# A change to a kernel

A Trainium2 kernel in raw Bass. Each change is traced through the code before it is run; then its result is given, and at the end why.

## The inputs

From the reference program:

~~~python
kernel_name = 'mk_conv_seq_d2_conv_nhwc512_r2_5fb94e'
~~~

The reference program's inputs, by name, type and shape:

~~~text
x: float32 [4, 32, 32, 256]
L0_conv_ln_g: float32 [256]
L0_conv_ln_b: float32 [256]
L0_conv_wq: float32 [256, 256]
L0_conv_bq: float32 [256]
L0_conv_wv: float32 [256, 256]
L0_conv_bv: float32 [256]
L0_conv_dw_w: float32 [256, 1, 7, 7]
L0_conv_dw_b: float32 [256]
L0_conv_pw_w: float32 [2, 256, 1, 1]
L0_conv_mq_w: float32 [256, 256]
L0_conv_mq_b: float32 [256]
L0_conv_mk_w: float32 [256, 256]
L0_conv_mk_b: float32 [256]
L0_conv_mv_w: float32 [256, 256]
L0_conv_mv_b: float32 [256]
L0_conv_mo_w: float32 [256, 256]
L0_conv_mo_b: float32 [256]
L0_conv_mlp_w: float32 [256, 256]
L0_conv_mlp_b: float32 [256]
L1_conv_w_theta: float32 [256, 32]
L1_conv_b_theta: float32 [32]
L1_conv_w_phi: float32 [256, 32]
L1_conv_b_phi: float32 [32]
L1_conv_w_g: float32 [256, 128]
L1_conv_b_g: float32 [128]
L1_conv_w_o: float32 [128, 256]
L1_conv_b_o: float32 [256]
L1_conv_sigma: float32 []
~~~

## The kernel

This version passes the check below. Parts that the changes do not touch are left out, as marked.

~~~python
from contextlib import ExitStack
import numpy as np
import concourse.bass as bass
from concourse import mybir
F32 = mybir.dt.float32
F32R = mybir.dt.float32r
I32 = mybir.dt.int32
ALU = mybir.AluOpType
ACT = mybir.ActivationFunctionType
AX = mybir.AxisListType
P = 128
B, H, W, C = 4, 32, 32, 256
HW = H * W
NT = HW // P
CB = C // P
R, KS = 2, 7
HG_, WG_ = H // R, W // R
S_ = HG_ * WG_
NH = 8
HD = C // NH
HQ = P // HD
NHG = NH // HQ
NJ = HW // C
# ... lines 24 to 27 left out
HALF = HW // 2
# ... lines 29 to 32 left out
K_ID = 0
# ... lines 34 to 48 left out
    def __init__(self, sem, per, unit=1):
        self.sem, self.per, self.unit = sem, per, unit
    def at(self, b, n):
        assert 1 <= n <= self.per
        return (b * self.per + n) * self.unit
# ... lines 54 to 56 left out
        self.empty, self.full, self.done = earlier, earlier + 1, earlier + 1
class Ring:
    def __init__(self, tiles, filled, drained, order):
        self.order = order
# ... lines 61 to 71 left out
    at = UNITS * b + s - back
# ... lines 73 to 80 left out
def in_front(b, s, stage):
    slots_of = FRONT_SLOTS_OF_1 if b == 0 else FRONT_SLOTS
    return b + 1 < B and slots_of.get(stage) == s
# ... lines 84 to 103 stand in the diff
            order += [("mlp", m, 0, jp) for jp in range(2)] * post
        if s == 2 and b:
            order += [("vh", b)] * cur
# ... lines 107 to 149 left out
    order = []
    for b, s in slots():
        for half in range(2):
# ... lines 153 to 158 left out
    order = []
# ... lines 160 to 167 left out
def build(nc, a, out):
# ... lines 169 to 172 left out
    with ctx:
        def sb(name, shape, dt=F32):
            return ctx.enter_context(nc.sbuf_tensor(name, shape, dt))
        def sem(name):
            return ctx.enter_context(nc.semaphore(name))
        consts = sb("consts", [P, K_M32])
        ident = consts[:, K_ID:K_ID + P]
        refs = consts[:, K_REF:K_REF + 4]
        wq = sb("wq", [P, CB, C])
# ... lines 182 to 184 left out
        mo = sb("mo", [P, CB, C])
        mlp = sb("mlp", [P, CB, C])
        w_tp = sb("w_tp", [P, CB, 4 * C8])
        w_g = sb("w_g", [P, CB, C2])
        w_o = sb("w_o", [P, C])
# ... lines 190 to 196 stand in the diff
        bq_c, bv_c = cols[:, 0, 0:2], cols[:, 0, 2:4]
        mqb_c, mkb_c = cols[:, 1, 4:6], cols[:, 1, 6:8]
# ... lines 199 to 202 left out
        bqh_c, bkh_c = cols[:, 0, 22:24], cols[:, 0, 24:26]
        conv_w = sb("conv_w", [P, 8, TAPS, TAPS, 32])
# ... lines 205 to 210 stand in the diff
        corners = sb("corners", [P, 2, 2, 2 * C])
        qpad = sb("qpad", [P, 4, PLANE, PLANE])
# ... lines 213 to 223 left out
        k_parts = cstack[:, 0].rearrange("p k r x -> p (k r x)")[:, 0:2 * NHG * S_].rearrange(
# ... lines 225 to 228 left out
        k_st = sb("k_st", [P, 2, HQ, NHG, S_], F32R)
        q_st = sb("q_st", [P, NH, HW], F32R)
        vh = sb("vh", [P, 2, C])
# ... lines 232 to 235 left out
        att = sb("att", [P, NHG, HW])
# ... lines 237 to 242 left out
        zt = sb("zt", [P, CB, HW])
        th_st = sb("th_st", [P, HW], F32R)
        ph_st = sb("ph_st", [P, S_], F32R)
# ... lines 246 to 256 left out
        m32 = tmp[:, 3328:3328 + 32]
        t_mq = zt[:, 0, 0:512].rearrange("p (t c) -> p t c", t=2)
# ... lines 259 to 264 stand in the diff
        qpad1 = att[:].rearrange("p g s -> p (g s)")[:, 0:4 * PLANE * PLANE].rearrange(
            "p (q r x) -> p q r x", q=4, r=PLANE)
        ps_s = ctx.enter_context(nc.psum_tensor("ps_s", [P, 4, S_], F32))
        ps_t = ctx.enter_context(nc.psum_tensor("ps_t", [P, 4, S_], F32))
# ... lines 269 to 277 left out
        def signal(name, per, unit=1):
            return Signal(sem(name), per, unit)
# ... lines 280 to 283 left out
        minus_rows = sem("minus_rows")
        P_EPS, P_ROWS, P_TAPS, P_QPAD, P_QPAD1, P_ONES, P_CONV, P_BV = 1, 2, 3, 4, 5, 6, 11, 13
        D_ORDERS, D_COLS, D_BIAS, D_ALL = 2, 3, 5, 6
# ... lines 287 to 294 stand in the diff
        ln1_dev = signal("ln1_dev", 1)
        ln1_scaled = signal("ln1_scaled", NT)
        xln_ready = signal("xln_ready", NT)
        conv_in = [signal(f"conv_in{cb}", 4, 16) for cb in range(CB)]
        conv_done = signal("conv_gelu", 1)
        pos_step = signal("pos_step", 5)
        row_done = signal("row_done", 2)
        ramp_step = signal("ramp_step", 6)
# ... lines 303 to 309 stand in the diff
        max_hi = signal("max_hi", UNITS)
        max_in = [signal(f"max_in{k}", UNITS, 16) for k in range(2)]
        den_log = signal("den_log", UNITS)
        rden_done = signal("rden_done", UNITS)
        ln2_stat = signal("ln2_stat", NT)
        ln2_aggr = signal("ln2_aggr", NT)
# ... lines 316 to 327 left out
        class Loads:
            def __init__(self, name):
                self.sem, self.pairs = sem(name), []
            def add(self, dst, src):
# ... lines 332 to 334 left out
            def add_to_all_rows(self, dst, src):
                self.add(dst, src.rearrange("(a c) -> a c", a=1).broadcast_to([P, C]))
            def start(self, eng):
                for dst, src in self.pairs:
                    eng.dma_start(dst, src).then_inc(self.sem, 16)
            def wait(self, eng):
                eng.wait_ge(self.sem, 16 * len(self.pairs))
        for_q, for_norm, for_image, for_conv, for_taps, for_fused, for_keys, for_rest = [
# ... lines 343 to 350 left out
        for at, name in ((0, "bq"), (2, "bv"), (4, "mq_b"), (6, "mk_b"), (8, "ln_g"), (10, "ln_b"), (12, "dw_b")):
# ... lines 352 to 363 left out
        for_keys.add_matrix(t_mk, a["L0_conv_mk_w"])
# ... lines 365 to 371 stand in the diff
            for_rest.add_matrix(w_tp[:, :, row * C8:(row + 1) * C8], a["L1_conv_w_theta"])
        for_rest.add_matrix(w_tp[:, :, 3 * C8:4 * C8], a["L1_conv_w_phi"])
        for_rest.add_matrix(w_g[:], a["L1_conv_w_g"])
        for_rest.add(w_o[:], a["L1_conv_w_o"])
# ... lines 376 to 396 left out
        def over_rows(row, n):
            return row[:].rearrange("p (a c) -> p a c", a=1).broadcast_to([P, n, C])
# ... lines 399 to 405 left out
        def _(sp):
            def load_a(b):
                if b:
                    sp.wait_ge(xln_ready.sem, xln_ready.at(b - 1, NT))
                rows = x_rows[b].rearrange("(t p) c -> p t c", p=P)
                for half in range(2):
                    sp.dma_start(xa[:, half * NJ:(half + 1) * NJ], rows[:, half * NJ:(half + 1) * NJ]
                                 ).then_inc(xa_in[half].sem, 16)
# ... lines 414 to 428 left out
            def behind_max_row(b, u):
                sp.wait_ge(max_in[u % 2].sem, max_in[u % 2].at(b, 2 * (u // 2) + 2))
            def stack_conv(b, cb):
                for jp in range(2):
                    k = dense.use("qimg", b, cb, jp)
                    sp.wait_ge(k.drained, k.done)
# ... lines 435 to 437 left out
                if b:
                    k = dense.use("conv", b - 1, cb)
                    sp.wait_ge(k.filled, k.full)
                    if cb == 0:
                        for hg in range(NHG):
                            sp.wait_ge(k_in[hg].sem, k_in[hg].at(b - 1, 3))
                stack_planes(sp, b, cb, range(4))
            def stack_q(b, half, groups=range(NHG)):
                for hg in groups:
                    k = dense.use("qh", b, half, hg)
                    sp.wait_ge(k.drained, k.done)
                if b:
                    k = t_ring.use("t", b - 1, 4 * half + 3, 1)
                    sp.wait_ge(k.filled, k.full)
                for hg in groups:
                    for row, part in enumerate((0, 1, 0)):
                        sp.dma_start(
                            q_st[32 * row:32 * row + 32, hg * HQ:(hg + 1) * HQ, half * HALF:(half + 1) * HALF].bitcast(F32),
                            q_parts_tile(b, half)[:, part, hg, :].bitcast(F32)).then_inc(q_in[half][hg].sem, 16)
            def stack_k(b):
                k = dense.use("kh", b)
# ... lines 459 to 465 stand in the diff
                                     k_parts[:, part, hg, :].bitcast(F32)).then_inc(k_in[hg].sem, 16)
            def store(b):
                rows = out_rows[b].rearrange("(k p j) c -> p k j c", k=2, j=NJ)
                for cb in range(2):
                    for jp in range(2):
                        k = dense.use("o", b, cb, jp)
                        sp.wait_ge(k.drained, k.done)
                    sp.dma_start(rows[:, cb], z[b % 2][:, cb]).then_inc(out_stored.sem, 16)
            def slot(b, s):
                n, mm = b + 1, b - 2
                cur, front, fin = b < B, n < B, 0 <= mm < B
# ... lines 477 to 484 left out
                if b == B - 1:
# ... lines 486 to 488 left out
                    if s == 3:
                        behind_max_row(b, 2)
                        sp.wait_ge(out_stored.sem, out_stored.at(b - 2, 2))
# ... lines 492 to 501 left out
                if in_front(b, s, "kh"):
                    stack_k(n)
            load_a(0)
# ... lines 505 to 520 stand in the diff
            store(B - 2)
            store(B - 1)
            sp.wait_ge(out_stored.sem, out_stored.at(B - 1, 2))
        @block.tensor
        def _(pe):
            def turn_weights(w, ps):
                for nt in range(2):
# ... lines 528 to 533 stand in the diff
                        ins = pe.matmul(ps[:, kt, :], wt[:, nt, kt * P:(kt + 1) * P], m[:, nt, :],
                                        start=nt == 0, stop=nt == 1)
# ... lines 536 to 542 left out
            def setup_queries():
                for_fused.wait(pe)
# ... lines 545 to 556 left out
            def setup_values():
                for_keys.wait(pe)
# ... lines 559 to 570 left out
                ins.then_inc(ring.use(*key).filled, 1)
# ... lines 572 to 579 stand in the diff
                    for jj in range(2):
                        for kt in range(2):
                            t = 4 * jp + 2 * jj + kt
                            ins = pe.matmul(ps[:, jj, :], xln_tile(b)[:, t, cb * P:(cb + 1) * P], wq[:, kt, :],
                                            start=kt == 0, stop=kt == 1)
                    close_bank(ins, dense, "qimg", b, cb, jp)
# ... lines 586 to 607 left out
            def queries(b, half, groups=range(NHG)):
                for hg in groups:
                    ps = open_bank(dense, "qh", b, half, hg)
                    for kt in range(2):
                        ins = pe.matmul(ps[:].rearrange("p a s -> p (a s)"), w_qh[:, kt, hg * P:(hg + 1) * P],
                                        xln_tile(b)[:, kt:NT:2, half * P:(half + 1) * P], start=kt == 0, stop=kt == 1)
                    close_bank(ins, dense, "qh", b, half, hg)
# ... lines 615 to 660 left out
            def values_mixed(b, u):
                hg, _ = unit_at(u)
# ... lines 663 to 677 left out
            def project(b, cb, jp):
                ps = open_bank(dense, "z", b, cb, jp)
                if jp == 0:
                    read_by(v_ring, "v", b, 4 * cb + 3)
# ... lines 682 to 689 stand in the diff
                    ps = open_bank(dense, "znt", b, cb, kt)
                    if kt == 0:
                        pe.wait_ge(zn_done.sem, zn_done.at(b, (cb + 1) * NJ))
                    for j in range(NJ):
# ... lines 694 to 777 left out
            def slot(b, s):
                n, m, mm = b + 1, b - 1, b - 2
                cur, post, fin = b < B, 0 <= m < B, 0 <= mm < B
# ... lines 781 to 794 left out
                if s == 0 and fin:
# ... lines 796 to 802 stand in the diff
                    mix1(mm, 1)
                if s == 0 and cur:
# ... lines 805 to 812 stand in the diff
                    value_rows(b)
# ... lines 814 to 855 left out
                if in_front(b, s, "kh"):
                    keys(n)
                if s == 6 and post:
                    scores1(m, 1)
# ... lines 860 to 871 stand in the diff
            setup_vectors()
# ... lines 873 to 879 left out
            queries(0, 0, [0])
# ... lines 881 to 890 stand in the diff
                values(m, UNITS - 3)
# ... lines 892 to 921 left out
                mix1(m, 0)
# ... lines 923 to 929 stand in the diff
        def await_bank(eng, ring, *key):
# ... lines 931 to 936 left out
        def _(act):
# ... lines 938 to 946 left out
            def row_deviation(b):
                with_exp()
                act.wait_ge(ln1_aggr.sem, ln1_aggr.at(b, NT))
                act.activation(rs1[:], mv1[:, :, 1], ACT.Ln, bias=eps[:]).then_inc(ln1_log.sem, 1)
                act.wait_ge(ln1_log.sem, ln1_log.at(b, 1))
                act.activation(rs1[:], rs1[:], ACT.Exp, scale=-0.5).then_inc(ln1_dev.sem, 1)
            def residual_deviation(b, cb):
                with_exp()
                rows = slice(cb * NJ, (cb + 1) * NJ)
                act.wait_ge(ln2_aggr.sem, ln2_aggr.at(b, (cb + 1) * NJ))
                act.activation(rs2[:, rows], mv2[:, rows, 1], ACT.Ln, bias=eps[:]).then_inc(ln2_log.sem, 1)
                act.wait_ge(ln2_log.sem, ln2_log.at(b, cb + 1))
                act.activation(rs2[:, rows], rs2[:, rows], ACT.Exp, scale=-0.5).then_inc(ln2_dev.sem, 1)
            def conv_gelu(b, cb):
                with_gelu()
                if cb == conv_halves(b)[0]:
                    k = dense.use("conv", b, cb)
                    act.wait_ge(k.drained, k.done)
                    act.activation(gel[:, cb, :], gel[:, cb, :], ACT.Gelu).then_inc(conv_done.sem, 1)
                else:
                    ps = await_bank(act, dense, "conv", b, cb)
                    drain(act.activation(gel[:, cb, :], ps[:, 0, :], ACT.Gelu, bias=dwb_c[:, cb:cb + 1]),
                          dense, "conv", b, cb)
            def offset_tanh(b):
                with_gelu()
                ps = await_bank(act, dense, "off", b)
                drain(act.activation(pos[:], ps[:, 0, 0:4], ACT.Tanh), dense, "off", b)
            def query_hi(b, half):
                if half and b:
                    last = [(q_in[0][hg], b) for hg in range(NHG)]
                elif b == 1:
                    last = [(q_in[0][hg], 0) for hg in range(NHG)]
                else:
                    last = [(q_in[1][hg], b - 1) for hg in range(NHG)] if b else []
                for hg in range(NHG):
                    if last:
                        parts, of = last[hg]
                        act.wait_ge(parts.sem, parts.at(of, 3))
                    ps = await_bank(act, dense, "qh", b, half, hg)
                    act.activation(q_parts_tile(b, half)[:, 0, hg, :], ps[:].rearrange("p a s -> p (a s)"),
                                   ACT.Identity, bias=bqh_c[:, hg:hg + 1]).then_inc(q_hi_done.sem, 1)
# ... lines 988 to 995 stand in the diff
                if n >= 2:
                    act.wait_ge(max_in[n % 2].sem, 32 * (n // 2))
                act.activation(mx_t[0:HQ, u % 2, :], ps[0:HQ, 0, :], ACT.Copy).then_inc(max_hi.sem, 1)
            def exps(b, u, pr):
# ... lines 1000 to 1003 left out
                drain(act.activation(prob[:, u % 2, 2 * pr:2 * pr + 2].rearrange("p h m s -> p (h m) s"), ps_t[:],
                                     ACT.Exp), t_ring, "t", b, u, pr)
            def denominators(b, u):
                with_exp()
                await_bank(act, v_ring, "v", b, u)
                if UNITS * b + u:
                    k = v_ring.use("v", *divmod(UNITS * b + u - 1, UNITS))
                    act.wait_ge(k.drained, k.done)
# ... lines 1012 to 1014 left out
            def norm_turned(b, cb):
                for kt in range(CB):
                    ps = await_bank(act, dense, "znt", b, cb, kt)
                    drain(act.activation(turned_tile(b)[:, kt, cb * HALF:(cb + 1) * HALF], ps[:].rearrange("p a s -> p (a s)"),
# ... lines 1019 to 1035 left out
            def phi_hi(b):
                act.wait_ge(ph_pooled.sem, ph_pooled.at(b, 2))
                for row in range(3):
                    act.activation(ph_st[row * C8:(row + 1) * C8], ph_pool, ACT.Identity,
                                   bias=bph_c[2 * C8:3 * C8]).then_inc(ph_step.sem, 1)
# ... lines 1041 to 1050 left out
            def exps1(b, lh):
                with_exp()
                ps = await_bank(act, ring_of_t1(b, lh), "t1", b, lh)
                drain(act.activation(turned_tile(b)[:, :, lh * HALF:(lh + 1) * HALF],
                                     ps[:].rearrange("p (m a) s -> p m (a s)", m=2), ACT.Exp),
                      ring_of_t1(b, lh), "t1", b, lh)
            def slot(b, s):
# ... lines 1058 to 1073 left out
                if s == 6 and post:
                    theta_hi(m, 1)
# ... lines 1076 to 1082 stand in the diff
                if unit_of(b, s, 3):
                    denominators(*unit_of(b, s, 3))
                if in_front(b, s, "qh1") and b == 0:
                    query_hi(n, 1)
# ... lines 1087 to 1137 left out
            def setup_queries():
                act.wait_ge(setup_pe, 1)
                setup_copy(t_wqt, ps_s[:, 0:2, :])
                for_fused.wait(act)
                heads_inside(t_mqp, t_mq)
            def setup_weights():
                act.wait_ge(setup_pe, 2)
                setup_copy(t_wvt, ps_s[:, 2:4, :])
                for_keys.wait(act)
                heads_inside(t_mkp, t_mk)
                act.wait_ge(setup_pe, 3)
                setup_copy(w_qh[:], ps_t[:, 0:2, :])
            def setup_values():
                act.wait_ge(setup_pe, 6)
# ... lines 1152 to 1159 stand in the diff
            row_deviation(0)
            setup_queries()
            for_keys.start(act)
            for cb in range(CB):
                for jp in range(2):
                    k = dense.use("qimg", 0, cb, jp)
                    act.wait_ge(k.drained, k.done)
# ... lines 1167 to 1169 left out
            conv_gelu(0, 0)
            conv_gelu(0, 1)
# ... lines 1172 to 1189 stand in the diff
                for_conv.wait(dve)
                setup_copy(vec_rows[:, 1, :].rearrange("r (d h) -> r d h", h=HQ),
# ... lines 1192 to 1197 left out
            def setup_bias():
                dve.wait_ge(setup_pe, 5)
                dve.wait_ge(setup_dve, D_COLS)
                dve.tensor_tensor(bqh_c, ps_v[:, 1, 0:2], mqb_c, ALU.add).then_inc(setup_dve, 1)
                dve.tensor_tensor(bkh_c, ps_v[:, 1, 2:4], mkb_c, ALU.add).then_inc(setup_dve, 1)
            def setup_values():
# ... lines 1204 to 1216 stand in the diff
                    if t % NJ == 0:
                        dve.wait_ge(xa_in[t // NJ].sem, xa_in[t // NJ].at(b, 1))
                    dve.bn_stats(st1[:, t, :], xa[:, t, :]).then_inc(ln1_stat.sem, 1)
                if NT - 1 not in tiles:
                    return
                dve.wait_ge(ln1_stat.sem, ln1_stat.at(b, NT))
                for t in range(NT):
                    dve.bn_aggr(mv1[:, t, :], st1[:, t, :]).then_inc(ln1_aggr.sem, 1)
            def row_scale(b, tiles):
                if 0 in tiles:
                    dve.wait_ge(ln1_aggr.sem, ln1_aggr.at(b, NT))
                for t in tiles:
                    dve.scalar_tensor_tensor(xa[:, t, :], xa[:, t, :], mv1[:, t, 0:1], lng_all[:], ALU.subtract,
                                             ALU.mult).then_inc(ln1_scaled.sem, 1)
            def row_shift(b, tiles):
                dve.wait_ge(ln1_dev.sem, ln1_dev.at(b, 1))
                if b >= 2 and 0 in tiles:
                    for hg in range(NHG):
                        await_bank(dve, dense, "qh", 0 if b == 2 else b - 1, 1, hg)
                for t in tiles:
                    dve.wait_ge(ln1_scaled.sem, ln1_scaled.at(b, t + 1))
                    dve.scalar_tensor_tensor(xln_tile(b)[:, t, :], xa[:, t, :], rs1[:, t:t + 1], lnb_all[:],
                                             ALU.mult, ALU.add).then_inc(xln_ready.sem, 1)
# ... lines 1240 to 1252 stand in the diff
                            qpad_tile(b, cb)[:, q::2, 8 * jp + 2:8 * jp + 10, 2:2 + W // 2],
                            ps[:].rearrange("p a (r q x u) -> p q u (a r) x", q=2, u=2, x=W // 2)[:, q],
                            bq_all[:].rearrange("p a (r q x u) -> p q u (a r) x", q=2, u=2, x=W // 2)[:, q], ALU.add)
                    drain(ins, dense, "qimg", b, cb, jp)
            def query_lo(b, half, groups=range(NHG)):
                for hg in groups:
                    ps = await_bank(dve, dense, "qh", b, half, hg)
                    dve.wait_ge(q_hi_done.sem, q_hi_done.at(b, 2 * half + hg + 1))
                    parts = q_parts_tile(b, half)
                    drain(dve.scalar_tensor_tensor(parts[:, 1, hg, :], ps[:].rearrange("p a s -> p (a s)"),
                                                   bqh_c[:, hg:hg + 1], parts[:, 0, hg, :].bitcast(F32),
                                                   ALU.add, ALU.subtract), dense, "qh", b, half, hg)
            def conv_out(b, cb):
                ps = await_bank(dve, dense, "conv", b, cb)
                drain(dve.tensor_scalar(gel[:, cb, :], ps[:, 0, :], dwb_c[:, cb:cb + 1], None, ALU.add),
                      dense, "conv", b, cb)
            def positions(b):
                k = dense.use("off", b)
                dve.wait_ge(k.drained, k.done)
                dve.scalar_tensor_tensor(pos[:], pos[:], POS_SCALE, refs, ALU.mult, ALU.add).then_inc(pos_step.sem, 1)
                dve.wait_ge(pos_step.sem, pos_step.at(b, 1))
                dve.tensor_scalar(base[:], pos[:], -0.5, 0.0, ALU.add, ALU.max).then_inc(pos_step.sem, 1)
                dve.wait_ge(pos_step.sem, pos_step.at(b, 2))
                dve.tensor_scalar(base[:], base[:], float(W - 2), ROUND, ALU.min, ALU.add).then_inc(pos_step.sem, 1)
# ... lines 1277 to 1285 left out
            def corner_weights(b):
                dve.tensor_tensor(ramps[:, 0, :], pos[:], base[:], ALU.subtract).then_inc(ramp_step.sem, 1)
                dve.scalar_tensor_tensor(ramps[:, 1, :], base[:], 1.0, pos[:], ALU.add, ALU.subtract
                                         ).then_inc(ramp_step.sem, 1)
                dve.wait_ge(ramp_step.sem, ramp_step.at(b, 2))
                flat = ramps[:].rearrange("p c k -> p (c k)")
                dve.tensor_scalar(falling[:], flat, -1.0, 1.0, ALU.mult, ALU.add).then_inc(ramp_step.sem, 1)
                dve.wait_ge(ramp_step.sem, ramp_step.at(b, 3))
                dve.scalar_tensor_tensor(falling[:], flat, 1.0, falling[:], ALU.add, ALU.min).then_inc(ramp_step.sem, 1)
                dve.wait_ge(ramp_step.sem, ramp_step.at(b, 4))
                dve.tensor_scalar(flat, falling[:], 0.0, None, ALU.max).then_inc(ramp_step.sem, 1)
                dve.wait_ge(ramp_step.sem, ramp_step.at(b, 5))
                by_axis = ramps[:].rearrange("p c (s o) -> p o c s", o=2)
                down = by_axis[:, 0].rearrange("p (c a) s -> p c a s", a=1).broadcast_to([P, 2, 2, 2])
                across = by_axis[:, 1].rearrange("p (a c) s -> p a c s", a=1).broadcast_to([P, 2, 2, 2])
                dve.tensor_tensor(corner_w[:], down, across, ALU.mult).then_inc(ramp_step.sem, 1)
            def sampled(b):
                for st in range(2):
                    dve.wait_ge(corners_in[st].sem, corners_in[st].at(b, 2))
                    if st == 0:
                        dve.wait_ge(ramp_step.sem, ramp_step.at(b, 6))
                    for n in range(4):
                        below, right = divmod(n, 2)
                        corner = corners[:, st, below, right * C:(right + 1) * C]
                        weight = corner_w[:, below, right, st:st + 1]
                        if n == 0:
                            ins = dve.tensor_scalar(samp[:, st, :], corner, weight, None, ALU.mult)
                        else:
                            dve.wait_ge(samp_step.sem, samp_step.at(b, 4 * st + n))
                            ins = dve.scalar_tensor_tensor(samp[:, st, :], corner, weight, samp[:, st, :], ALU.mult,
                                                           ALU.add)
# ... lines 1317 to 1326 stand in the diff
                drain(dve.tensor_tensor(vh[:], ps[:], over_rows(bvh_all, 2), ALU.add), dense, "vh", b)
# ... lines 1328 to 1337 left out
            def normalise(b, u):
                hg, c0 = unit_at(u)
                dve.wait_ge(rden_done.sem, rden_done.at(b, u + 1))
                if b == 0 and u == 0:
# ... lines 1342 to 1348 stand in the diff
                    drain(dve.tensor_tensor(part, ps[:], part, ALU.add), dense, "z", b, cb, jp)
                    k = dense.use("z", b, cb, jp)
                    dve.wait_ge(k.drained, k.done)
# ... lines 1352 to 1356 left out
                for n in range(first, last):
                    dve.bn_aggr(mv2[:, n, :], st2[:, n - first, :]).then_inc(ln2_aggr.sem, 1)
# ... lines 1359 to 1368 left out
            def outputs(b, cb, parts=range(2)):
                for jp in parts:
                    k = dense.use("mlp", b, cb, jp)
                    part = z[b % 2][:, cb, 2 * jp:2 * jp + 2, :]
                    dve.wait_ge(k.drained, k.done)
                    dve.tensor_tensor(part, part, norm_tile(b, cb)[:, 2 * jp:2 * jp + 2, :], ALU.add).then_inc(y_done.sem, 1)
# ... lines 1375 to 1379 left out
            def theta_phi(b, lh):
# ... lines 1381 to 1384 left out
                part = th_st[mid_rows, n].rearrange("p (j q) -> p j q", j=NJ)
# ... lines 1386 to 1390 left out
            def phi_lo(b):
                dve.wait_ge(ph_pooled.sem, ph_pooled.at(b, 2))
                dve.wait_ge(ph_step.sem, ph_step.at(b, 3))
                lo = ph_st[2 * C8:3 * C8]
# ... lines 1395 to 1407 left out
            def result_rows(b, cb, parts=range(2)):
                for jp in parts:
                    ps = await_bank(dve, dense, "o", b, cb, jp)
                    for jj in range(2):
                        j = 2 * jp + jj
                        n = cb * NJ + j
                        part = z[b % 2][:, cb, j, :]
# ... lines 1415 to 1419 left out
            def result_weights(b):
# ... lines 1421 to 1423 left out
                dve.wait_ge(k.drained, k.done)
# ... lines 1425 to 1428 left out
            def slot(b, s):
                n, m, mm = b + 1, b - 1, b - 2
                cur, front, post, fin = b < B, n < B, 0 <= m < B, 0 <= mm < B
                if unit_of(b, s, 1):
                    maxima_lo(*unit_of(b, s, 1))
                if in_front(b, s, "qh1") and b:
# ... lines 1435 to 1440 stand in the diff
                    row_shift(n, range(NJ, NT))
                if s == 2 and b == 0:
                    row_stats(n + 1)
                if s == 2 and in_front(b, 1, "qimg1"):
                    q_image(n, 1)
# ... lines 1446 to 1463 stand in the diff
                    residual(m, 1)
# ... lines 1465 to 1475 left out
                if in_front(b, s, "qh1") and b == 0:
                    query_lo(n, 1)
                if in_front(b, s, "conv0") and b == 0:
# ... lines 1479 to 1508 stand in the diff
            def tail(m):
# ... lines 1510 to 1535 left out
            for_norm.wait(dve)
# ... lines 1537 to 1539 left out
            for_image.wait(dve)
            dve.wait_ge(setup_pool, P_QPAD1)
            q_image(0, 0)
# ... lines 1543 to 1552 stand in the diff
            setup_bias()
# ... lines 1554 to 1575 stand in the diff
                    if part == 0:
                        pool.wait_ge(max_hi.sem, max_hi.at(b, u + 1))
                    else:
                        k = dense.use("mxt", b, u)
                        pool.wait_ge(k.drained, k.done)
                    pool.dma_start(q_st[96 + part:97 + part, hg * HQ:(hg + 1) * HQ, c0:c0 + S_].bitcast(F32),
                                   mx_t[32 * part:32 * part + HQ, u % 2, :].bitcast(F32)).then_inc(max_in[u % 2].sem, 16)
            def outputs(b, cb):
                for jp in range(2):
                    k = dense.use("mlp", b, cb, jp)
                    part = z[b % 2][:, cb, 2 * jp:2 * jp + 2, :]
                    pool.wait_ge(k.drained, k.done)
                    pool.tensor_tensor(part, part, norm_tile(b, cb)[:, 2 * jp:2 * jp + 2, :], ALU.add).then_inc(y_done.sem, 1)
            def sampled(b, st):
                pool.wait_ge(corners_in[st].sem, corners_in[st].at(b, 2))
                if st == 0:
                    pool.wait_ge(ramp_step.sem, ramp_step.at(b, 6))
                    k = dense.use("vh", b - 1)
                    pool.wait_ge(k.filled, k.full)
                for n in range(4):
                    below, right = divmod(n, 2)
                    corner = corners[:, st, below, right * C:(right + 1) * C]
                    weight = corner_w[:, below, right, st:st + 1]
                    pool.tensor_scalar(corner if n else samp[:, st, :], corner, weight, None, ALU.mult
                                       ).then_inc(weighted.sem if n else samp_step.sem, 1)
                for n in range(1, 4):
                    below, right = divmod(n, 2)
                    pool.wait_ge(weighted.sem, weighted.at(b - 1, 3 * st + n))
                    pool.wait_ge(samp_step.sem, samp_step.at(b, 4 * st + n))
                    pool.tensor_tensor(samp[:, st, :], samp[:, st, :], corners[:, st, below, right * C:(right + 1) * C],
                                       ALU.add).then_inc(samp_step.sem, 1)
            def max_row1(b):
                for part in range(2):
                    if part == 0:
                        pool.wait_ge(max1_hi.sem, max1_hi.at(b, 1))
                    else:
                        k = dense.use("mxt1", b)
                        pool.wait_ge(k.drained, k.done)
                    pool.dma_start(th_st[96 + part:97 + part, :].bitcast(F32),
                                   mx1_t[:, part, :].bitcast(F32)).then_inc(max1_in.sem, 16)
# ... lines 1616 to 1626 left out
            def slot(b, s):
# ... lines 1628 to 1630 left out
                if in_front(b, s, "off"):
# ... lines 1632 to 1639 stand in the diff
                    for st in range(2) if b else (s - 4,):
# ... lines 1641 to 1654 stand in the diff
                    pool.wait_ge(setup_pool, P_ONES + 2 * px + py)
# ... lines 1656 to 1658 left out
            pool.wait_ge(xln_ready.sem, xln_ready.at(0, NT))
# ... lines 1660 to 1666 left out
                    ALU.mult).then_inc(setup_pool, 1)
# ... lines 1668 to 1674 stand in the diff
            max_row1(B - 1)
# ... lines 1676 to 1697 left out
~~~

## The check

Each version is built for the chip and then run in the instruction-level simulator with its race detector on. The run must end, and the outputs must be finite and agree with the reference within bounds. A version can fail by a data race, a semaphore race, a deadlock, NaN or inf, wrong values, a read of memory that it has not written, or a refusal by the build. The simulator fills memory that was never written with NaN and refuses most reads of bytes that still belong to an earlier tile. The race detector takes semaphore waits and drains, with what follows from them, as order. Queue order serves between TensorE's matmuls and transposes, except in the row-tile case below; on another engine it does not order a compute instruction's write after an earlier compute instruction's read, whatever the distance. It also counts as data races, when nothing orders them, two engines on one PSUM bank and 32-partition quadrant, reads included; two matmuls from different row tiles of one tiling mode into one bank and quadrant; and two Pool instructions in which different Q7 cores both read or both write the same 16 partitions, the cores being counted from each operand's start partition. A wait on an engine's compute instruction covers its earlier compute instructions. Most reads of SBUF or PSUM bytes last written under another tensor's name are refused, padding included.

## Change 1, to the kernel above

~~~diff
--- before.py
+++ after.py
@@ -84,20 +84,21 @@
 def dense_order():
     order = [("qimg", 0, cb, jp) for cb in range(CB) for jp in range(2)]
     order += [("conv", 0, cb) for cb in range(CB)] + [("off", 0), ("qh", 0, 0, 0)]
-    order += [("qimg", 1, 1, jp) for jp in range(2)] + [("qh", 0, 0, 1)] + [("qh", 0, 1, hg) for hg in range(NHG)] + [("kh", 0)] + [("qimg", 1, 0, jp) for jp in range(2)]
+    order += [("qimg", 1, 1, jp) for jp in range(2)] + [("qh", 0, 0, 1), ("kh", 0)] + [("qh", 0, 1, hg) for hg in range(NHG)]
     for b, s in slots():
         n, m, mm = b + 1, b - 1, b - 2
         cur, post, fin = b < B, 0 <= m < B, 0 <= mm < B
         if unit_of(b, s, 1):
             order += [("mxt", *unit_of(b, s, 1))]
         if b == 0 and s == 0:
-            order += [("vh", b)]
+            order += [("vh", b)] + [("qimg", n, 0, jp) for jp in range(2)]
         if in_front(b, s, "off"):
             order += [("off", n)]
         if s == 0:
             order += ([("den", mm)] + [("o", mm, 0, jp) for jp in range(2)]) * fin
-            order += [("qimg", n, 0, jp) for jp in range(2)] * (in_front(b, s, "qimg0") and not fin)
+            order += [("qimg", n, 0, 0)] * (in_front(b, s, "qimg0") and not fin)
             order += [("znt", m, 0, kt) for kt in range(CB)] * post
+            order += [("qimg", n, 0, 1)] * (in_front(b, s, "qimg0") and not fin)
             order += [("o", mm, 1, jp) for jp in range(2)] * fin
             order += [("qimg", n, 0, jp) for jp in range(2)] * (in_front(b, s, "qimg0") and fin)
         if s == 1:
@@ -190,7 +191,6 @@
         bq_all = sb("bq_all", [P, 2, C])
         lng_all = sb("lng_all", [P, C])
         lnb_all = sb("lnb_all", [P, C])
-        mob_all = sb("mob_all", [P, C])
         bo_all = sb("bo_all", [P, C])
         bvh_all = sb("bvh_all", [P, C])
         cols = sb("cols", [P, 3, 32])
@@ -205,6 +205,7 @@
         ones = sb("ones", [P, 32])
         eps = sb("eps", [P, 1])
         mlpb_hl = sb("mlpb_hl", [P, C], F32R)
+        mob_hl = sb("mob_hl", [P, C], F32R)
         ones_r = sb("ones_r", [P, P], F32R)
         xa = sb("xa", [P, NT, C])
         xln = sb("xln", [P, NT, C])
@@ -259,6 +260,7 @@
         t_mk = zt[:, 0, 512:1024].rearrange("p (t c) -> p t c", t=2)
         mvb_all = zt[:, 1, 0:C]
         mlpb_all = rden1
+        mob_all = zt[:, 1, C + 3 * P:C + 3 * P + C]
         vec_rows = zt[0:N_ROWS, 1, C:C + 3 * P].rearrange("p (n c) -> p n c", n=3)
         taps = tmp[:, 3360:3360 + 8 * KS * KS].rearrange("p (k y x) -> p k y x", k=8, y=KS)
         taps_by_plane = tmp[:, 3752:3752 + 8 * TAPS * TAPS].rearrange("p (k y x) -> p k y x", k=8, y=TAPS)
@@ -287,8 +289,8 @@
         A_WQT, A_MQP, A_WVT, A_MKP, A_QUERY, A_KEY, A_ALL = 1, 2, 3, 4, 5, 6, 7
         xa_in = [signal(f"xa_in{half}", 1, 16) for half in range(2)]
         z_in = [signal(f"z_in{half}", 1, 16) for half in range(2)]
-        z_biased = signal("z_biased", 4)
         bias_rows_done = sem("bias_rows_done")
+        BIAS_EMPTY, BIAS_OF_MLP, BIAS_OF_OUTPUT = 3, 6, 9
         ln1_stat = signal("ln1_stat", NT)
         ln1_aggr = signal("ln1_aggr", NT)
         ln1_log = signal("ln1_log", 1)
@@ -303,7 +305,8 @@
         corners_in = [signal(f"corners_in{st}", 2, 16) for st in range(2)]
         samp_step = signal("samp_step", 8)
         weighted = signal("weighted", 6)
-        k_hi_done = signal("k_hi_done", 1)
+        k_hi_done = signal("k_hi_done", NHG)
+        k_lo_done = signal("k_lo_done", 1)
         k_in = [signal(f"k_in{hg}", 3, 16) for hg in range(NHG)]
         q_hi_done = signal("q_hi_done", 2 * NHG)
         q_in = [[signal(f"q_in{half}_{hg}", 3, 16) for hg in range(NHG)] for half in range(2)]
@@ -365,7 +368,7 @@
         for_keys.add_matrix(t_mv, a["L0_conv_mv_w"])
         for_keys.add_to_all_rows(mvb_all[:], a["L0_conv_mv_b"])
         for_rest.add_matrix(mo[:], a["L0_conv_mo_w"])
-        for_rest.add_to_all_rows(mob_all[:], a["L0_conv_mo_b"])
+        for_rest.add_to_all_rows(mob_all, a["L0_conv_mo_b"])
         for_rest.add_matrix(mlp[:], a["L0_conv_mlp_w"])
         for_image.add_to_all_rows(mlpb_all, a["L0_conv_mlp_b"])
         for row in range(3):
@@ -459,7 +462,9 @@
                 for hg in range(NHG):
                     for row, part in enumerate((0, 0, 1)):
                         if part == 0:
-                            sp.wait_ge(k_hi_done.sem, k_hi_done.at(b, 1))
+                            sp.wait_ge(k_hi_done.sem, k_hi_done.at(b, hg + 1))
+                        elif hg == 0:
+                            sp.wait_ge(k_lo_done.sem, k_lo_done.at(b, 1))
                         else:
                             sp.wait_ge(k.drained, k.done)
                         sp.dma_start(k_st[32 * row:32 * row + 32, b % 2, :, hg, :].bitcast(F32),
@@ -505,16 +510,18 @@
             for_image.start(sp)
             sp.wait_ge(setup_pool, P_ROWS)
             for_conv.start(sp)
-            for_rest.start(sp)
-            load_a(1)
             stack_conv(0, 0)
             stack_conv(0, 1)
+            load_a(1)
+            for_rest.start(sp)
             stack_q(0, 0, [0])
             stack_conv(1, 1)
             stack_k(0)
             stack_q(0, 0, [1])
             stack_conv(1, 0)
+            behind_max_row(0, 0)
             load_a(2)
+            behind_max_row(0, 1)
             stack_q(0, 1)
             for b, s in slots():
                 slot(b, s)
@@ -528,6 +535,11 @@
                     for kt in range(2):
                         ins = pe.transpose(ps[:, nt, kt * P:(kt + 1) * P], w[:, kt, nt * P:(nt + 1) * P], ident)
                 ins.then_inc(setup_pe, 1)
+            def keep_clock():
+                for _ in range(4):
+                    for nt in range(2):
+                        for kt in range(2):
+                            pe.transpose(ps_t[:, nt, kt * P:(kt + 1) * P], wq[:, kt, nt * P:(nt + 1) * P], ident)
             def multiply_weights(wt, m, ps):
                 for kt in range(2):
                     for nt in range(2):
@@ -572,8 +584,8 @@
             def read_by(ring, *key):
                 k = ring.use(*key)
                 pe.wait_ge(k.drained, k.done)
-            def q_image(b, cb):
-                for jp in range(2):
+            def q_image(b, cb, parts=range(2)):
+                for jp in parts:
                     ps = open_bank(dense, "qimg", b, cb, jp)
                     if cb == conv_halves(b)[0]:
                         pe.wait_ge(xln_ready.sem, xln_ready.at(b, (jp + 1) * NJ))
@@ -682,8 +694,9 @@
                 for jj in range(2):
                     j = 2 * jp + jj
                     for hg in range(NHG):
-                        ins = pe.matmul(ps[:, jj, :], att[:, hg, cb * HALF + j * P:cb * HALF + (j + 1) * P],
-                                        mo[:, hg, :], start=hg == 0, stop=hg == 1)
+                        pe.matmul(ps[:, jj, :], att[:, hg, cb * HALF + j * P:cb * HALF + (j + 1) * P],
+                                  mo[:, hg, :], start=hg == 0, stop=False)
+                    ins = pe.matmul(ps[:, jj, :], ones_r[:], mob_hl[:], start=False, stop=True)
                 close_bank(ins, dense, "z", b, cb, jp)
             def turn_rows(b, cb):
                 for kt in range(CB):
@@ -796,7 +809,7 @@
                     sums1(mm)
                     mix1(mm, 0)
                 if in_front(b, s, "qimg0") and not fin:
-                    q_image(n, 0)
+                    q_image(n, 0, [0])
                 if s == 0 and post:
                     turn_rows(m, 0)
                 if s == 0 and fin:
@@ -805,8 +818,9 @@
                     scores(b, s, 0)
                 if s == 0 and b == 0:
                     value_rows(b)
-                if in_front(b, s, "qimg0") and fin:
                     q_image(n, 0)
+                if in_front(b, s, "qimg0"):
+                    q_image(n, 0, range(2) if fin else [1])
                 if s == 1 and post:
                     mlp_rows(m, 0)
                 if s == 2 and cur and b:
@@ -860,12 +874,14 @@
                 if s == 7:
                     if b == 0:
                         for_rest.wait(pe)
+                        pe.wait_ge(bias_rows_done, BIAS_OF_OUTPUT)
                     for lh in range(2):
                         project(b, 0, lh)
                         if post:
                             shifted1(m, lh)
             for_q.wait(pe)
             turn_weights(wq, ps_s[:, 0:2, :])
+            keep_clock()
             q_image(0, 0)
             q_image(0, 1)
             setup_queries()
@@ -881,10 +897,9 @@
             q_image(1, 1)
             queries(0, 0, [1])
             setup_values()
-            queries(0, 1)
             pe.wait_ge(setup_act, A_ALL)
             keys(0)
-            q_image(1, 0)
+            queries(0, 1)
             def tail(m):
                 max_rows(m, UNITS - 1)
                 shifted(m, UNITS - 2, 0)
@@ -923,7 +938,7 @@
                 mix1(m, 1)
             pe.wait_ge(setup_dve, D_ALL)
             pe.wait_ge(minus_rows, 2)
-            pe.wait_ge(bias_rows_done, 5)
+            pe.wait_ge(bias_rows_done, BIAS_OF_MLP)
             for b, s in slots():
                 slot(b, s)
             tail(B - 1)
@@ -988,8 +1003,8 @@
             def key_hi(b):
                 ps = await_bank(act, dense, "kh", b)
                 for hg in range(NHG):
-                    ins = act.activation(k_parts[:, 0, hg, :], ps[:, hg, :], ACT.Identity, bias=bkh_c[:, hg:hg + 1])
-                ins.then_inc(k_hi_done.sem, 1)
+                    act.activation(k_parts[:, 0, hg, :], ps[:, hg, :], ACT.Identity, bias=bkh_c[:, hg:hg + 1]
+                                   ).then_inc(k_hi_done.sem, 1)
             def max_out(b, u):
                 ps = await_bank(act, dense, "mxt", b, u)
                 n = UNITS * b + u
@@ -1076,7 +1091,7 @@
                     phi_hi(m)
                 if s == 7 and post:
                     max_out1(m)
-                if s == 5 and n + 1 < B:
+                if s == (5 if b else 4) and n + 1 < B:
                     row_deviation(n + 1)
                 if unit_of(b, s, 2):
                     exps(*unit_of(b, s, 2), 1)
@@ -1152,8 +1167,8 @@
                 setup_copy(w_kh[:], ps_t[:, 2:4, :])
                 act.wait_ge(setup_pe, 7)
                 setup_copy(w_vh[:], ps_s[:, 0:2, :])
+            for_norm.start(act)
             for_q.start(act)
-            for_norm.start(act)
             for_taps.start(act)
             for_fused.start(act)
             act.wait_ge(setup_pool, P_EPS)
@@ -1172,18 +1187,14 @@
             offset_tanh(0)
             act.wait_ge(setup_dve, D_BIAS)
             query_hi(0, 0)
-            query_hi(0, 1)
             setup_values()
             key_hi(0)
+            query_hi(0, 1)
             for b, s in slots():
                 slot(b, s)
             tail(B - 1)
         @block.vector
         def _(dve):
-            dve.memset(k_st[96:98].bitcast(F32), -1.0).then_inc(minus_rows, 1)
-            dve.memset(ph_st[96:98, :].bitcast(F32), -1.0).then_inc(minus_rows, 1)
-            dve.memset(ones_r[:].bitcast(F32), 1.0).then_inc(bias_rows_done, 1)
-            dve.memset(mlpb_hl[:].bitcast(F32), 0.0).then_inc(bias_rows_done, 1)
             def setup_copy(dst, src):
                 dve.tensor_copy(dst, src).then_inc(setup_dve, 1)
             def setup_orders():
@@ -1204,13 +1215,13 @@
                 dve.wait_ge(setup_pe, 8)
                 for_keys.wait(dve)
                 dve.tensor_tensor(bvh_all[:], ps_s[:, 2, :], mvb_all[:], ALU.add).then_inc(setup_dve, 1)
-            def bias_row_parts():
-                dve.wait_ge(bias_rows_done, 2)
+            def bias_row_parts(parts, bias, done):
+                dve.wait_ge(bias_rows_done, done)
                 lo = 32
-                dve.tensor_copy(mlpb_hl[0:1], mlpb_all[0:1]).then_inc(bias_rows_done, 1)
-                dve.tensor_copy(mlpb_hl[lo:lo + 1], mlpb_all[lo:lo + 1]).then_inc(bias_rows_done, 1)
-                dve.wait_ge(bias_rows_done, 4)
-                dve.tensor_tensor(mlpb_hl[lo:lo + 1], mlpb_all[lo:lo + 1], mlpb_hl[lo:lo + 1].bitcast(F32),
+                dve.tensor_copy(parts[0:1], bias[0:1]).then_inc(bias_rows_done, 1)
+                dve.tensor_copy(parts[lo:lo + 1], bias[lo:lo + 1]).then_inc(bias_rows_done, 1)
+                dve.wait_ge(bias_rows_done, done + 2)
+                dve.tensor_tensor(parts[lo:lo + 1], bias[lo:lo + 1], parts[lo:lo + 1].bitcast(F32),
                                   ALU.subtract).then_inc(bias_rows_done, 1)
             def row_stats(b, tiles=range(NT)):
                 for t in tiles:
@@ -1240,13 +1251,13 @@
             def row_norm(b, tiles):
                 row_scale(b, tiles)
                 row_shift(b, tiles)
-            def q_image(b, cb):
+            def q_image(b, cb, parts=range(2)):
                 if b >= 2 and cb:
                     dve.wait_ge(conv_in[0].sem, conv_in[0].at(b, 4))
                 elif b:
                     k = 1 if b > 2 else 0
                     dve.wait_ge(conv_in[cb or k].sem, conv_in[cb or k].at(b - 1, 4))
-                for jp in range(2):
+                for jp in parts:
                     ps = await_bank(dve, dense, "qimg", b, cb, jp)
                     for q in range(2):
                         ins = dve.tensor_tensor(
@@ -1317,10 +1328,12 @@
                         ins.then_inc(samp_step.sem, 1)
             def key_lo(b):
                 ps = await_bank(dve, dense, "kh", b)
-                dve.wait_ge(k_hi_done.sem, k_hi_done.at(b, 1))
                 for hg in range(NHG):
+                    dve.wait_ge(k_hi_done.sem, k_hi_done.at(b, hg + 1))
                     ins = dve.scalar_tensor_tensor(k_parts[:, 1, hg, :], ps[:, hg, :], bkh_c[:, hg:hg + 1],
                                                    k_parts[:, 0, hg, :].bitcast(F32), ALU.add, ALU.subtract)
+                    if hg == 0:
+                        ins.then_inc(k_lo_done.sem, 1)
                 drain(ins, dense, "kh", b)
             def value_rows(b):
                 ps = await_bank(dve, dense, "vh", b)
@@ -1342,7 +1355,7 @@
                     dve.wait_ge(conv_in[1].sem, conv_in[1].at(1, 4))
                 drain(dve.tensor_tensor(att[:, hg, c0:c0 + S_], ps_v[:, 0, :], rden[:], ALU.mult), v_ring, "v", b, u)
             def residual(b, cb):
-                dve.wait_ge(z_biased.sem, z_biased.at(b, 2 * cb + 2))
+                dve.wait_ge(z_in[cb].sem, z_in[cb].at(b, 1))
                 for jp in range(2):
                     ps = await_bank(dve, dense, "z", b, cb, jp)
                     part = z[b % 2][:, cb, 2 * jp:2 * jp + 2, :]
@@ -1435,6 +1448,8 @@
                     query_lo(n, 1)
                 if s and cur:
                     maxima(b, s, 0)
+                if s and in_front(b, s - 1, "off"):
+                    corner_weights(n)
                 if s == 0 and post:
                     residual_norm(m, 0)
                 if in_front(b, s, "qimg0") and b > 1:
@@ -1446,18 +1461,20 @@
                 if in_front(b, s, "off"):
                     positions(n)
                 if s == 4 and b and n + 1 < B:
-                    row_stats(n + 1)
+                    row_scale(n + 1, range(NT))
                 if s == 0 and fin:
                     result(mm)
                     result_rows(mm, 1)
                 if in_front(b, s, "qimg0") and not fin:
-                    q_image(n, 0)
+                    q_image(n, 0, [0])
                 if s == 0 and cur:
                     maxima(b, s, 0)
-                if in_front(b, s, "qimg0") and fin:
-                    q_image(n, 0)
+                if in_front(b, s, "qimg0"):
+                    q_image(n, 0, range(2) if fin else [1])
                 if s == (2 if b else 0) and cur:
                     value_rows(b)
+                if s == 0 and b == 0:
+                    q_image(n, 0)
                 if in_front(b, s, "conv0") and b:
                     conv_out(n, conv_halves(n)[0])
                 if s == 3 and post:
@@ -1479,30 +1496,30 @@
                     conv_out(n, conv_halves(n)[0])
                 if s == 2 and b == 0:
                     row_scale(n + 1, range(NT))
+                if s == 6 and b == 0:
+                    row_shift(n + 1, range(NJ))
+                    for_rest.wait(dve)
+                    bias_row_parts(mob_hl, mob_all, BIAS_OF_MLP)
                 if s == 6 and post:
                     maxima1(m, 0)
                 if s == 3 and post:
                     theta_phi(m, 0)
+                    if n + 1 < B:
+                        row_stats(n + 1)
                     g_rows(m, 0)
                 if in_front(b, s, "qh0"):
                     query_lo(n, 0)
                 if s == 3 and post:
                     residual_norm(m, 1)
-                if in_front(b, s, "off"):
-                    corner_weights(n)
-                if s == 4 and b and n + 1 < B:
-                    row_scale(n + 1, range(NT))
                 if s == 6 and post:
                     g_rows(m, 1)
                 if in_front(b, s, "kh"):
                     key_lo(n)
                 if s == 6 and post:
                     maxima1(m, 1)
-                if b == 0 and s in (5, 7):
-                    row_shift(n + 1, range(NJ) if s == 5 else range(NJ, NT))
+                if b == 0 and s == 7:
+                    row_shift(n + 1, range(NJ, NT))
                 if s == 7 and cur:
-                    if b == 0:
-                        for_rest.wait(dve)
                     residual(b, 0)
                 if s == 7 and b and n + 1 < B:
                     row_shift(n + 1, range(NJ))
@@ -1543,10 +1560,10 @@
             q_image(0, 1)
             row_stats(1)
             setup_columns()
-            bias_row_parts()
+            bias_row_parts(mlpb_hl, mlpb_all, BIAS_EMPTY)
             row_scale(1, range(NT))
+            conv_out(0, 0)
             row_shift(1, range(NT))
-            conv_out(0, 0)
             for_q.wait(dve)
             positions(0)
             corner_weights(0)
@@ -1554,22 +1571,16 @@
             dve.wait_ge(setup_dve, D_BIAS)
             query_lo(0, 0, [0])
             q_image(1, 1)
+            sampled(0)
             query_lo(0, 0, [1])
-            sampled(0)
-            query_lo(0, 1)
             key_lo(0)
             setup_values()
-            q_image(1, 0)
+            query_lo(0, 1)
             for b, s in slots():
                 slot(b, s)
             tail(B - 1)
         @block.gpsimd
         def _(pool):
-            def bias_rows(b, half):
-                pool.wait_ge(z_in[half].sem, z_in[half].at(b, 1))
-                for jp in range(2):
-                    part = z[b % 2][:, half, 2 * jp:2 * jp + 2, :]
-                    pool.tensor_tensor(part, part, over_rows(mob_all, 2), ALU.add).then_inc(z_biased.sem, 1)
             def max_row(b, u):
                 hg, c0 = unit_at(u)
                 for part in range(2):
@@ -1632,8 +1643,6 @@
                     gather(n)
                 if s == 1 and 0 <= m < B:
                     outputs(m, 0)
-                if s == (4 if 0 < b < B - 1 else 5 if b else 6):
-                    bias_rows(b, 0)
                 if s == 4 and 0 <= m < B:
                     outputs(m, 1)
                 if s in ((5,) if b else (4, 5)) and n < B:
@@ -1641,14 +1650,19 @@
                         sampled(n, st)
                 if s == 7 and 0 <= m < B:
                     max_row1(m)
-                if s == (6 if b else 7):
-                    bias_rows(b, 1)
             pool.memset(eps[:], EPS).then_inc(setup_pool, 1)
             pool.memset(vec_rows[:], 0.0).then_inc(setup_pool, 1)
             pool.memset(taps_by_plane, 0.0).then_inc(setup_pool, 1)
             pool.memset(qpad[:], 0.0).then_inc(setup_pool, 1)
             pool.memset(qpad1, 0.0).then_inc(setup_pool, 1)
             pool.memset(ones[:], 1.0).then_inc(setup_pool, 1)
+            pool.memset(ones_r[:].bitcast(F32), 1.0).then_inc(bias_rows_done, 1)
+            pool.memset(mlpb_hl[:].bitcast(F32), 0.0).then_inc(bias_rows_done, 1)
+            pool.memset(mob_hl[:].bitcast(F32), 0.0).then_inc(bias_rows_done, 1)
+            pool.wait_ge(bias_rows_done, BIAS_EMPTY)
+            pool.memset(ph_st[96:98, :].bitcast(F32), -1.0).then_inc(minus_rows, 1)
+            pool.wait_ge(minus_rows, 1)
+            pool.memset(k_st[96:98].bitcast(F32), -1.0).then_inc(minus_rows, 1)
             for_taps.wait(pool)
             for px in range(2):
                 for py in range(2):
@@ -1668,7 +1682,6 @@
             pool.wait_ge(setup_dve, D_COLS)
             pool.tensor_copy(t_bv, bv_c.rearrange("p (t a) -> p t a", a=1).broadcast_to([P, 2, P])).then_inc(setup_pool, 1)
             gather(0)
-            for_rest.wait(pool)
             for b, s in slots():
                 slot(b, s)
             max_row(B - 1, UNITS - 1)
~~~

### Trace

1. The diff, hunk by hunk.
- `dense_order`: "kh" 0 before "qh" 0,1; "qimg" 1,0 after "vh" 0 in slot (0,0); "qimg" n,0 split round "znt".
- `mob_all` becomes a view of `zt`; new tile `mob_hl` [128, 256] F32R.
- `z_biased` removed; `BIAS_EMPTY, BIAS_OF_MLP, BIAS_OF_OUTPUT = 3, 6, 9`.
- `k_hi_done` counts 2 per batch; new `k_lo_done`.
- SP: `stack_k` waits per group; `load_a(1)` and `for_rest.start` move behind `stack_conv(0, 1)`; two `behind_max_row` added.
- PE: `keep_clock` writes `ps_t[:, 0:2]`; `q_image` takes parts; `project` gains a bias matmul; prologue reordered; new waits on `bias_rows_done`.
- ACT: `key_hi` increments per group; `row_deviation(2)` to slot 4; `query_hi(0, 1)` after `key_hi(0)`.
- DVE: memsets removed; `bias_row_parts` parameterised; `key_lo` waits per group; `residual` waits on `z_in`; slot work moved.
- Pool: `bias_rows` and `for_rest.wait(pool)` removed; five memsets added.

2. Bytes of `mob_all`. C + 3P = 640, so it is `zt[:, 1, 640:896]`, inside HW = 1024. `mvb_all` holds 0:256 and `vec_rows` 256:640, so nothing overlaps. The `for_rest` DMA writes it under the name `zt`. DVE reads it in slot (0,6) after `for_rest.wait(dve)`. The lines that first put working data into `zt` are left out. `mob_hl` replaces `mob_all` at equal size, 1 KiB per partition.

3. Count on `bias_rows_done`. Three Pool memsets give 3. `bias_row_parts(mlpb_hl, mlpb_all, 3)` waits 3, copies twice (5), waits 5, subtracts (6). PE waits 6. The second call waits 6, gives 8, waits 8, gives 9; PE waits 9 in slot (0,7). Can another set of increments meet a wait? Pool's wait for 3 and DVE's wait for 3 can only be met by the three memsets, since DVE increments only after its own wait. Pool's wait for 3 is not ordered against DVE's later increments. That is an ordinary counting wait: the increments that first reach 3 are unique. The two memsets on `minus_rows` are separated by `pool.wait_ge(minus_rows, 1)`, and the first is behind the wait for 3. The three bias memsets span 128 partitions from 0, so each Q7 core keeps its own 16.

4. Bias matmul in `project`. `ones_r` is [128,128], `mob_hl` [128,256], output `ps[:, jj, :]`, both operands F32R in SBUF. For jj = 0: start, add, add. For jj = 1 the start clears the bank's bits after group 0 is complete. `mob_hl` is fully written by the memset, and rows 0 and 32 carry the two parts, so the sum over rows is the bias. `residual` now waits `z_in[cb].at(b, 1)`, the wait that the removed `bias_rows` made, so the load into `z` stays ordered.

5. `keep_clock`. It reads `wq` after `for_q.wait(pe)` and writes `ps_t[:, 0:2]`, 512 floats, bank 0 of `ps_t`. Readers of `ps_t` wait `setup_pe` 3 or later, and those increments sit on later PE instructions; matmuls complete in program order. No other engine touches that bank earlier.

6. The key bank. PE's `keys(0)` fills one dense bank, `ps[:, hg, :]` with S_ = 256 floats per group. The dense banks are used as `ps[:, jj, :]` with two parts of 256, and as one 512-column matmul output in `queries`. So hg = 0 and hg = 1 are the two halves of one 2 KiB bank, on partitions 0 to 127.

7. Old order on that bank. `key_hi` incremented once, on the hg = 1 activation. `key_lo` waited `k_hi_done.at(b, 1)` before both of its reads. All ACT reads preceded all DVE reads.

8. New order, b = 0. ACT issues `act.activation(k_parts[:, 0, 0, :], ps[:, 0, :], ...)` with increment to 1, then `ps[:, 1, :]` with increment to 2. DVE in trip hg = 0 waits `k_hi_done.at(0, 1)` = 1 and reads `ps[:, 0, :]`. Is ACT's read of `ps[:, 1, :]` ordered with DVE's read of `ps[:, 0, :]`? The wait for 1 covers the first activation only. ACT has no wait between its two activations. Do earlier DVE waits cover the second one? In the prologue they include `await_bank` "kh" (PE filled), `q_hi_done.at(0, 2)` (before `key_hi`), and the corner waits of `sampled(0)`. PE's `keys(0)` precedes `key_hi`. None reaches an ACT instruction after `key_hi`, because `query_hi(0, 1)` follows it and `query_lo(0, 1)` follows `key_lo(0)`. The Trainium skill, page "PSUM — Partial Sum Buffer", states that a ScalarE read and a VectorE read on one bank and quadrant collide even at disjoint columns. The check counts this pair as a data race. The two reads are unordered, and they repeat for b = 1 (wait 3, second read gives 4), b = 2 and b = 3.

9. `stack_k` counts. hg = 0, rows 0 and 1 wait `k_hi_done.at(b, 1)`; row 2 waits `k_lo_done.at(b, 1)`, set on DVE's hg = 0 instruction. hg = 1 waits `at(b, 2)`, then `k.drained`, set on the hg = 1 instruction. Each DMA source is covered.

10. Dense order in the prologue. List: qimg 1,1; qh 0,0,1; kh 0; qh 0,1,0; qh 0,1,1; then in slot (0,0) vh 0 and qimg 1,0. PE: `q_image(1, 1)`, `queries(0, 0, [1])`, `keys(0)`, `queries(0, 1)`, then `value_rows(0)`, `q_image(1, 0)`. DVE drains in the same order. ACT runs `setup_values`, `key_hi(0)`, `query_hi(0, 1)`, so `setup_act` reaches A_ALL before PE needs it for `keys(0)`. These agree.

11. SP order. `stack_conv(1, 0)` needs qimg 1,0 drained in DVE slot (0,0), which needs scores fed by `stack_k(0)` and `stack_q(0, 0, ...)`, all issued earlier. `behind_max_row(0, 0)` waits `max_in[0]` at 2·16 = 32 and `behind_max_row(0, 1)` waits `max_in[1]` at 32, from Pool's units 0 and 1, before `stack_q(0, 1)`. Whether units 0 and 1 use only half 0 depends on `unit_at`, which is left out.

12. Row statistics. For b = 0, ACT's `row_deviation(2)` at slot 4 needs `row_stats(2)` from DVE slot 2, and `row_shift` follows at slots 6 and 7. For b = 1, `row_stats(3)` runs at slot 3, `row_scale` at 4, `row_deviation` at 5, `row_shift` at 7. The producer comes first each time. `corner_weights(n)` now runs one slot after `positions(n)`; the slot numbers in `FRONT_SLOTS` are left out, so its place against Pool's `sampled` cannot be run.

13. Weighing. The bias counts, operands and dense order close. The hang questions of steps 11 and 12 rest on unseen lines and would arise in the slots, later than the prologue. The unordered ACT and DVE reads of the "kh" bank in step 8 hold on every schedule, since no semaphore links them, and occur first in `key_lo(0)` in the prologue. The forecast is a data race, reported as a PSUM bank conflict between `key_hi` for hg = 1 and `key_lo` for hg = 0.

Verdict before the run: it fails with a data race (chance of passing: 4 in 100).

### Result

The version failed with a data race.

~~~text
PsumBankConflict: PSUM bank conflict (core 0): DVE READ(ps_d2) and the earlier Activation READ(ps_d2) both use PSUM bank 7, partitions 0-31, and nothing orders them: the earlier instruction is Activation instruction #36 and engine DVE is only synchronized with Activation instructions through #35.
Prior Instruction I-3322 : ACT Activation out=[dt.float32r@cstack_set+256:[[2888, 128], [1, 256]]] in=[dt.float32@ps_d2_set+256:[[512, 128], [1, 256]], dt.float32@cols_set+25:[[96, 128], [1, 1]], 1, 0] func=ActivationFunctionType.Identity  update:S[k_hi_done]++1
Current Instruction I-4212 : DVE TensorScalarPtr wait:S[k_hi_done]>=1 out=[dt.float32r@cstack_set+512:[[2888, 128], [1, 256]]] in=[dt.float32@ps_d2_set:[[512, 128], [1, 256]], dt.float32@cols_set+24:[[96, 128], [1, 1]], dt.float32@cstack_set:[[2888, 128], [1, 256]]] op0=AluOpType.add reverse0=False op1=AluOpType.subtract reverse1=False apply_transpose=False is_tensor_scalar_addr=False is_scalar_tensor_tensor=True is_tensor_tensor_scan=False negate_second_output=False  update:S[k_lo_done]++1
~~~

## Trying a fix

Step 8 found this fault: Activation instruction #36 is the `hg = 1` read of bank 7, while `key_lo` has waited for `k_hi_done` 1, hence #35 only. The repair can put both activations before DVE's first read, as a count of `NHG` does; `stack_k` keeps its per-group waits.

~~~diff
--- before.py
+++ after.py
@@ -1329,6 +1329,6 @@
             def key_lo(b):
                 ps = await_bank(dve, dense, "kh", b)
+                dve.wait_ge(k_hi_done.sem, k_hi_done.at(b, NHG))
                 for hg in range(NHG):
-                    dve.wait_ge(k_hi_done.sem, k_hi_done.at(b, hg + 1))
                     ins = dve.scalar_tensor_tensor(k_parts[:, 1, hg, :], ps[:, hg, :], bkh_c[:, hg:hg + 1],
                                                    k_parts[:, 0, hg, :].bitcast(F32), ALU.add, ALU.subtract)
~~~

The wait for `k_hi_done.at(b, NHG)` puts both activations on the bank before DVE's first read, in every batch. ACT needs nothing from `key_lo` between its two activations, so no cycle arises, and `k_lo_done` still rises on the first DVE instruction for `stack_k`. The remaining risk is a second fault in the slots, where the moved `corner_weights`, row statistics and `load_a(2)` rest partly on left-out lines. Most printed counts and orders there agree, so a pass is likelier. Chance of passing: 82 in 100.

The patched version failed with a data race.

~~~text
RaceCondition: Single-core race (core 0)
WRITE(st1) without proper synchronization with prior op READ(st1) which is DVE instruction #246, but this WRITE is only synchronized with DVE instructions through #245.
Prior Instruction I-4485 : DVE BNStatsAggregate wait:S[ln2_stat]>=8 out=[dt.float32@mv2_set+8:[[16, 128], [1, 2]]] in=[dt.float32@st1_set:[[48, 128], [1, 6]]]  update:S[ln2_aggr]++1
Current Instruction I-4498 : DVE BNStats wait:S[xa_in0]>=64 out=[dt.float32@st1_set:[[48, 128], [1, 6]]] in=[dt.float32@xa_set:[[2048, 128], [1, 256]]]  update:S[ln1_stat]++1
~~~

### A second try, on top of the first

The PSUM conflict is gone; a second fault that it hid now shows. `ln2_stat>=8` and `mv2_set+8` mark DVE #246 as the `bn_aggr` of row tile 4 of batch 0, behind `residual(0, 1)`. `xa_in0>=64` marks the writer as `row_stats(3)`, tile 0. Both use `st1` bytes, and DVE is synchronized only through #245. The change moved `row_stats(n + 1)` from slot 4 into slot 3, ahead of `residual_norm(m, 1)`, which likely supplied the order by its wait for ACT's deviations. Queue order does not order a DVE write after an earlier read. The repair can wait for that batch's last aggregation: `ln2_aggr.at(m, NT)` covers all four reads. A wait in the slot keeps the move and leaves the calls of `row_stats` for batches 1 and 2 alone.

~~~diff
--- before.py
+++ after.py
@@ -1506,4 +1506,5 @@
                     theta_phi(m, 0)
                     if n + 1 < B:
+                        dve.wait_ge(ln2_aggr.sem, ln2_aggr.at(m, NT))
                         row_stats(n + 1)
                     g_rows(m, 0)
~~~

Only b = 1 reaches the new wait, with m = 0 and a count of 8. The eight increments come from DVE's own aggregations, already issued, so the wait cannot hang, and later increments follow it. It orders every `bn_aggr` read of `st1` before `row_stats(3)` writes. The later reuse of `st1` stays behind the `ln1_aggr` wait of `row_scale(3)`. What remains is a fault still further on, in the moved slot work or the tail. Chance of passing: 85 in 100.

The patched version passed the check.

The run confirms both orders in the simulator; the patched version was not run on a chip. The patch cures both faults. It gives up the overlap of DVE's hg = 0 read with ACT's hg = 1 read, which the bank forbids; the early k loads and the slot 3 statistics stay. The second hunk ran only together with the first. What `residual_norm` waits for is a guess at left-out lines, marked likely.

## Why change 1 failed

The rule for the "kh" bank is stated in the Trainium skill, page "PSUM — Partial Sum Buffer": two engines may not use one bank and quadrant together, two reads at disjoint columns included. Before the change, one increment on the last activation of `key_hi` put both ACT reads before any DVE read.

The second fault is a write after a read on one engine. The check does not take DVE's queue order as order there, whatever the distance, so the write of `st1` needs a wait or an explicit drain that covers the earlier `bn_aggr` reads of those bytes. The code names that source `st2[:, n - first, :]`. The declaration of `st2` is left out, and the message gives the tensor read as `st1`. Before the change, `row_stats(3)` stood in slot 4, behind `residual_norm(m, 1)` of slot 3, whose left-out lines likely hold such a wait.

By the same page a chip would raise `PSUM_COLLISION` with status 1004 when the reads of the bank overlap, and colliding readers mostly get wrong data (not run on a chip).

The trace in hindsight. The forecast was right for the first fault. Steps 6 to 8 decided it, and they hold. Step 6 inferred the bank shape from uses of `ps`, since the tensor's declaration is left out; the message confirms rows of 512 floats. Steps 2, 11 and 12 rested in part on left-out lines (`unit_at`, `FRONT_SLOTS`, later writers of `zt`), and the first run stopped before it could test them; the patched version passed with those parts unchanged.

Step 12 checked only the producer order of the moved row statistics. It did not ask which earlier reads of `st1` the moved writes must follow, and the second fault lay there. That `st2` uses the bytes of `st1` is not in the printed code, so the trace could have raised the question but not settled it. Step 13 therefore missed it: it named only hang questions for steps 11 and 12, and no race.

To carry over. When a wait between two engines is split from one per PSUM tile into one per part, check whether the parts share a bank and quadrant. If they do, every access of one engine to that bank and quadrant must be ordered with every access of the other, even when both only read and the columns differ. A wait for the first engine's last access, before the second engine's first, is one way; ordered turns are another. When work moves to an earlier slot, check also which earlier reads its writes must follow, on the same engine too and under every name that the bytes have.
